# A change to a kernel

A Trainium2 kernel in raw Bass. Each change is traced through the code before it is run; then its result is given, and at the end why.

## The inputs

The reference program's inputs, by name, type and shape:

~~~text
x: float32 [64, 128, 128]
ctx_768: float32 [64, 77, 96]
L0_xattn_Wq: float32 [128, 1024]
L0_xattn_Wk: float32 [96, 1024]
L0_xattn_Wv: float32 [96, 1024]
L0_xattn_Wo: float32 [1024, 128]
L0_xattn_bo: float32 [128]
L0_ffn_w_gate: float32 [512, 128]
L0_ffn_w_up: float32 [512, 128]
L0_ffn_w_down: float32 [128, 512]
~~~

## The kernel

This version passes the check below. Parts that the changes do not touch are left out, as marked.

~~~python
from contextlib import ExitStack
import concourse.bass as bass
from concourse import mybir
F32 = mybir.dt.float32
F32R = mybir.dt.float32r
BF16 = mybir.dt.bfloat16
ALU = mybir.AluOpType
ACT = mybir.ActivationFunctionType
AX = mybir.AxisListType
BATCHES, TOKENS, DIM = 64, 128, 128
KEYS, CTX_DIM = 77, 96
HEADS, HEAD_DIM = 16, 64
HIDDEN = 512
INNER = HEADS * HEAD_DIM
KP = KEYS + 1
KROWS = 128
GROUP = 4
# ... lines 18 to 24 stand in the diff
QMAX = 127.0
TINY = 1e-5
ROUND = 1.5 * 2.0 ** 23
SCALE = HEAD_DIM ** -0.5
S_COLS = (6 * KP, 6 * KP, 4 * KP)
def later(i, n):
    return not isinstance(i, int) or i >= n
def runs(b):
    return not isinstance(b, int) or 0 <= b < BATCHES
def next_group(i):
    return not isinstance(i, int) or i < BATCHES - GROUP
def has_next(i):
    return not isinstance(i, int) or i < BATCHES - 1
def steps(eng, step):
    for i in range(UNROLL):
        step(i, i, i // GROUP, 0)
    with eng.Fori(1, BATCHES // UNROLL - 1) as turn:
        for j in range(UNROLL):
            step(turn * UNROLL + j, j, turn * 2 + j // GROUP, turn)
    for i in range(BATCHES - UNROLL, BATCHES + LAG):
        step(i, i % UNROLL, i // GROUP, i // UNROLL)
def build(nc, x_d, ctx_d, wq_d, wk_d, wv_d, wo_d, bo_d, wf_d, out_d):
    with ExitStack() as stack:
        def sb(name, shape, dt=F32):
            return stack.enter_context(nc.sbuf_tensor(name, shape, dt))
        def bank(name):
            return stack.enter_context(nc.psum_tensor(name, [128, 512], F32))
        def sem(name):
            return stack.enter_context(nc.semaphore(name))
        at_hi = sb("at_hi", [CTX_DIM, HEADS, DIM], F32R)
        at_lo = sb("at_lo", [CTX_DIM, HEADS, DIM], F32R)
        wv_hi = sb("wv_hi", [CTX_DIM, INNER], F32R)
        wv_lo = sb("wv_lo", [CTX_DIM, INNER], F32R)
        wo = sb("wo", [128, INNER // 128, DIM])
        bo = sb("bo", [128, DIM])
        tern = sb("tern", [128, 3, HIDDEN], BF16)
        ident = sb("ident", [128, 128])
        mean_ones = sb("mean_ones", [128, 128])
        minus_half = sb("minus_half", [128, GROUP])
        eps = sb("eps", [128, GROUP])
        wsum = sb("wsum", [128, 3])
        wmean = sb("wmean", [128, 3])
        wscale = sb("wscale", [128, 3])
        wdeq = sb("wdeq", [128, 3])
        x_in = sb("x_in", [128, 2, GROUP, DIM])
        xn = sb("xn", [128, 2, GROUP, DIM])
        xb = sb("xb", [128, 2, GROUP, DIM])
        ctx_in = sb("ctx_in", [CTX_DIM, 2, GROUP, KP])
        ctx_hi = sb("ctx_hi", [CTX_DIM, 2, GROUP, KP], F32R)
        ctx_lo = sb("ctx_lo", [CTX_DIM, 2, GROUP, KP], F32R)
        g_hi = sb("g_hi", [128, 2, GROUP, HEADS * KP], F32R)
        g_lo = sb("g_lo", [128, 2, GROUP, HEADS * KP], F32R)
        out_sb = sb("out_sb", [128, 2, GROUP, DIM])
        bst1 = sb("bst1", [128, 2, GROUP, 6])
        mv1 = sb("mv1", [128, 2, GROUP, 2])
        rstd1 = sb("rstd1", [128, 2, GROUP])
        xt_hi = sb("xt_hi", [128, 2, TOKENS], F32R)
        xt_lo = sb("xt_lo", [128, 2, TOKENS], F32R)
# ... lines 83 to 91 stand in the diff
        mv2 = sb("mv2", [128, 2, 2])
        rstd2 = sb("rstd2", [128, 2])
        x2n = sb("x2n", [128, DIM])
        xmax = sb("xmax", [128, 2])
        xstep = sb("xstep", [128, 2])
        xscale = sb("xscale", [128, 2])
        x2r = sb("x2r", [128, DIM])
        x2t = sb("x2t", [128, TOKENS], BF16)
        fdeq = sb("fdeq", [128, 2, 2])
        hdeq = sb("hdeq", [128, 2])
        hbuf = sb("hbuf", [128, 4, HIDDEN])
        th, gs, hh, hr = (hbuf[:, n, :] for n in range(4))
        hmax = sb("hmax", [128, 2])
        hstep = sb("hstep", [128, 2])
        hscale = sb("hscale", [128, 2])
# ... lines 107 to 113 stand in the diff
        score_ps = stack.enter_context(nc.psum_tensor("score_ps", [128, 3, 512], F32))
# ... lines 115 to 126 stand in the diff
        wk_loaded = sem("wk_loaded")
        wv_loaded = sem("wv_loaded")
        wf_loaded = sem("wf_loaded")
        wo_loaded = sem("wo_loaded")
        bo_loaded = sem("bo_loaded")
        x_loaded = [sem("x_loaded0"), sem("x_loaded1")]
        ctx_loaded = [sem("ctx_loaded0"), sem("ctx_loaded1")]
        out_free = [sem("out_free0"), sem("out_free1")]
        consts = sem("consts")
        ident_ready = sem("ident_ready")
        padded = sem("padded")
        a_ready = sem("a_ready")
        at_hi_done = sem("at_hi_done")
        at_split = sem("at_split")
        wv_hi_done = sem("wv_hi_done")
        wv_split = sem("wv_split")
        wf_summed = sem("wf_summed")
        wmean_ready = sem("wmean_ready")
        wf_step = sem("wf_step")
        tern_ready = sem("tern_ready")
        s_ready = sem("s_ready")
        pt_ready = sem("pt_ready")
        v_ready = sem("v_ready")
        ot_ready = sem("ot_ready")
# ... lines 151 to 157 stand in the diff
        down_ready = sem("down_ready")
        g_ready = sem("g_ready")
        pt_copied = sem("pt_copied")
        v_copied = sem("v_copied")
        ot_copied = sem("ot_copied")
        ht_copied = sem("ht_copied")
        gate_tanh_done = sem("gate_tanh_done")
        h_rounded = sem("h_rounded")
        g_hi_done = sem("g_hi_done")
# ... lines 167 to 174 stand in the diff
        hmax_done = sem("hmax_done")
        hstep_done = sem("hstep_done")
        hscale_done = sem("hscale_done")
        bst2_done = sem("bst2_done")
        mv2_done = sem("mv2_done")
        x2n_done = sem("x2n_done")
        xmax_done = sem("xmax_done")
        xstep_done = sem("xstep_done")
        xscale_done = sem("xscale_done")
        x2r_done = sem("x2r_done")
        x2t_copied = sem("x2t_copied")
        xt_hi_done = sem("xt_hi_done")
        xt_split = sem("xt_split")
        y_added = sem("y_added")
        down_added = sem("down_added")
        ctx_hi_done = sem("ctx_hi_done")
        ctx_split = sem("ctx_split")
# ... lines 192 to 197 stand in the diff
        xn_done = sem("xn_done")
        xb_done = sem("xb_done")
        var2_done = sem("var2_done")
        rstd2_done = sem("rstd2_done")
        fdeq_done = sem("fdeq_done")
        hdeq_done = sem("hdeq_done")
        ddeq_done = sem("ddeq_done")
        block = stack.enter_context(nc.Block())
        @block.sync
        def _(sp):
            def load_group(g, p):
                sp.dma_start(x_in[:, p, :, :], x_d[:, bass.ds(g * GROUP, GROUP), :]).then_inc(x_loaded[p], 16)
                sp.dma_start(ctx_in[:, p, :, :], ctx_d[:, bass.ds(g * GROUP, GROUP), :]).then_inc(ctx_loaded[p], 16)
            def load_over(g, p):
                sp.wait_ge(xb_done, g - 1)
                sp.wait_ge(ctx_split, g - 1)
                load_group(g, p)
            def store_group(g, p):
                sp.wait_ge(down_added, g * GROUP + GROUP)
# ... lines 217 to 220 left out
            sp.dma_start(wk_raw, wk_d).then_inc(wk_loaded, 16)
            load_group(0, 0)
            sp.dma_start(wv_raw, wv_d).then_inc(wv_loaded, 16)
            sp.dma_start(bo[:, :], bo_d.broadcast_to([128, DIM])).then_inc(bo_loaded, 16)
            sp.dma_start(wf_raw, wf_d).then_inc(wf_loaded, 16)
            sp.dma_start(wo[:, :, :], wo_d).then_inc(wo_loaded, 16)
# ... lines 227 to 238 left out
        def _(pool):
            pool.memset(ident[:, :], 0.0).then_inc(consts, 1)
            pool.memset(mean_ones[:, :], 1.0 / (DIM * HIDDEN)).then_inc(consts, 1)
# ... lines 242 to 244 left out
            pool.affine_select(out=ident[:, :], in_=ident[:, :], compare_op=ALU.not_equal, fill=1.0,
                               base=0, pattern=[[-1, 128]], channel_multiplier=1).then_inc(ident_ready, 1)
            def norm_group(g, p):
                pool.wait_ge(mv1_done, g * GROUP + GROUP)
                pool.tensor_tensor(rstd1[:, p, :], mv1[:, p, :, 1], eps[:, :], ALU.add).then_inc(var1_done, 1)
                pool.wait_ge(var1_done, g + 1)
                pool.tensor_tensor(rstd1[:, p, :], rstd1[:, p, :], minus_half[:, :], ALU.pow)\
                    .then_inc(rstd1_done, 1)
                pool.wait_ge(rstd1_done, g + 1)
                whole = [128, GROUP, DIM]
                pool.tensor_tensor(xn[:, p, :, :], x_in[:, p, :, :], mv1[:, p, :, 0:1].broadcast_to(whole),
                                   ALU.subtract).then_inc(xc_done, 1)
                pool.wait_ge(xc_done, g + 1)
                pool.tensor_tensor(xn[:, p, :, :], xn[:, p, :, :], rstd1[:, p, :].unsqueeze(2).broadcast_to(whole),
                                   ALU.mult).then_inc(xn_done, 1)
            def add_bias(p):
                pool.tensor_tensor(xb[:, p, :, :], x_in[:, p, :, :],
                                   bo[:, :].unsqueeze(1).broadcast_to([128, GROUP, DIM]), ALU.add)\
# ... lines 263 to 272 stand in the diff
            def step(i, j, g, turn):
                k, p = j % GROUP, (j // GROUP) % 2
                b, q = i - 3, (j - 3) % 2
                if runs(b):
                    pool.wait_ge(mv2_done, b + 1)
                    pool.tensor_tensor(rstd2[:, q:q + 1], mv2[:, q, 1:2], eps[:, 0:1], ALU.add).then_inc(var2_done, 1)
                    pool.wait_ge(var2_done, b + 1)
                    pool.tensor_tensor(rstd2[:, q:q + 1], rstd2[:, q:q + 1], minus_half[:, 0:1], ALU.pow)\
                        .then_inc(rstd2_done, 1)
                if k == 0 and next_group(i):
                    norm_group(g + 1, 1 - p)
                if k == 2 and next_group(i):
                    if later(i, GROUP):
                        pool.wait_ge(y_added, i - 2)
                    add_bias(1 - p)
                if runs(b):
                    pool.wait_ge(xstep_done, b + 1)
                    if later(i, 5):
                        pool.wait_ge(up_used, b - 1)
                    pool.tensor_tensor(fdeq[:, q, :], wdeq[:, 0:2], xstep[:, q:q + 1].broadcast_to([128, 2]), ALU.mult)\
                        .then_inc(fdeq_done, 1)
                    pool.wait_ge(fdeq_done, b + 1)
                    pool.tensor_tensor(hdeq[:, q:q + 1], fdeq[:, q, 0:1], fdeq[:, q, 1:2], ALU.mult)\
                        .then_inc(hdeq_done, 1)
                b, q = i - 4, j % 2
                if runs(b):
                    pool.wait_ge(hstep_done, b + 1)
                    if later(i, 6):
# ... lines 301 to 306 stand in the diff
            for c in range(HEADS // HC):
                act.wait_ge(a_ready, c + 1)
                act.activation(at_hi[:, c * HC:(c + 1) * HC, :], a_bank(c)[0:CTX_DIM, :]
# ... lines 310 to 316 stand in the diff
                               .rearrange("p (b k) -> p b k", b=GROUP), ACT.Copy).then_inc(g_hi_done, 1)
            for h in range(HEADS):
                copy_g(h, 0, h)
            def step(i, j, g, turn):
                k, p = j % GROUP, (j // GROUP) % 2
                def copy_pt(c):
                    b = i - 1
                    if runs(b):
                        act.wait_ge(pt_ready, b * CHUNKS + c + 1)
                        act.activation(prob_t[0:KP, c * HC:(c + 1) * HC, :], copy_bank(f"pt{c}", j)[0:KP, :]
                                       .rearrange("p (h t) -> p h t", h=HC), ACT.Copy).then_inc(pt_copied, 1)
                def copy_next_g(n):
                    if next_group(i):
                        copy_g(i * GROUP + HEADS + n, 1 - p, k * HC + n)
# ... lines 331 to 364 stand in the diff
                if runs(i - 3):
                    q = (j - 3) % 2
                    act.wait_ge(gate_ready, i - 2)
                    act.wait_ge(fdeq_done, i - 2)
                    act.activation(th, copy_bank("gate", j)[:, :], ACT.Tanh, scale=fdeq[:, q, 0:1])\
                        .then_inc(gate_tanh_done, 1)
            steps(act, step)
        @block.vector
        def _(dve):
            def split_ctx(g, p, loads):
                dve.wait_ge(ctx_loaded[p], loads * 16)
# ... lines 376 to 387 left out
            def split_g(n, p, h):
                dve.wait_ge(g_hi_done, n + 1)
                lo, hi = (t[:, p, :, h * KP:(h + 1) * KP] for t in (g_lo, g_hi))
                dve.tensor_tensor(lo, g_ps[:, 0:GROUP * KP].rearrange("p (b k) -> p b k", b=GROUP),
                                  hi.bitcast(F32), ALU.subtract).then_inc(g_split, 1)
            def split_xt(b, use_bank, q):
                dve.wait_ge(xnt_ready, b + 1)
                dve.tensor_copy(xt_hi[:, q, :], use_bank[:, 0:TOKENS]).then_inc(xt_hi_done, 1)
                dve.wait_ge(xt_hi_done, b + 1)
                dve.tensor_tensor(xt_lo[:, q, :], use_bank[:, 0:TOKENS], xt_hi[:, q, :].bitcast(F32),
                                  ALU.subtract).then_inc(xt_split, 1)
            split_ctx(0, 0, 1)
            stats_group(0, 0, 1)
            for c in range(HEADS // HC):
                dve.wait_ge(at_hi_done, c + 1)
                hs = slice(c * HC, (c + 1) * HC)
                dve.scalar_tensor_tensor(at_lo[:, hs, :], a_bank(c)[0:CTX_DIM, :]
                                         .rearrange("p (h d) -> p h d", h=HC), SCALE,
                                         at_hi[:, hs, :].bitcast(F32), ALU.mult, ALU.subtract).then_inc(at_split, 1)
            dve.wait_ge(wv_hi_done, 1)
            dve.tensor_tensor(wv_lo[:, :], wv_raw, wv_hi[:, :].bitcast(F32), ALU.subtract).then_inc(wv_split, 1)
            split_xt(0, vec_bank("xnt", -1), 0)
            dve.wait_ge(wf_loaded, 16)
            dve.tensor_reduce(out=wsum[:, :], in_=wf_raw, axis=AX.X, op=ALU.add, apply_absolute_value=True)\
                .then_inc(wf_summed, 1)
# ... lines 413 to 419 stand in the diff
            dve.tensor_copy(wdeq[:, 1:3], wmean[:, 1:3]).then_inc(wf_step, 1)
            dve.wait_ge(wf_step, 4)
            for a in range(3):
                dve.tensor_scalar(wf_raw[:, a, :], wf_raw[:, a, :], wscale[:, a:a + 1], ROUND,
                                  ALU.mult, ALU.add).then_inc(wf_step, 1)
            dve.wait_ge(wf_step, 7)
            dve.tensor_scalar(wf_raw, wf_raw, -ROUND, 1.0, ALU.add, ALU.min).then_inc(wf_step, 1)
            dve.wait_ge(wf_step, 8)
            dve.tensor_scalar(tern[:, :, :], wf_raw, -1.0, None, ALU.max).then_inc(tern_ready, 1)
            def step(i, j, g, turn):
                k, p, q = j % GROUP, (j // GROUP) % 2, j % 2
                def h_silu():
                    dve.wait_ge(gate_tanh_done, i - 3)
                    dve.scalar_tensor_tensor(gs, th, 1.0, copy_bank("gate", j - 1)[:, :],
                                             ALU.add, ALU.mult).then_inc(gate_used, 1)
                def h_times_up():
                    dve.wait_ge(gate_used, i - 3)
                    dve.wait_ge(up_ready, i - 3)
                    dve.wait_ge(hdeq_done, i - 3)
                    dve.scalar_tensor_tensor(hh, vec_bank("up", j - 1)[:, :], hdeq[:, q:q + 1], gs,
                                             ALU.mult, ALU.mult).then_inc(up_used, 1)
                def h_max():
                    dve.wait_ge(up_used, i - 3)
                    dve.tensor_reduce(out=hmax[:, q:q + 1], in_=hh, axis=AX.X, op=ALU.max,
                                      apply_absolute_value=True).then_inc(hmax_done, 1)
                def h_step():
                    dve.wait_ge(hmax_done, i - 3)
                    dve.tensor_scalar(hstep[:, q:q + 1], hmax[:, q:q + 1], TINY, 1.0 / QMAX,
                                      ALU.max, ALU.mult).then_inc(hstep_done, 1)
                def h_scale():
                    dve.wait_ge(hstep_done, i - 3)
                    dve.reciprocal(hscale[:, q:q + 1], hstep[:, q:q + 1]).then_inc(hscale_done, 1)
                r = (j - 3) % 2
                def x2_stats():
                    dve.wait_ge(y_added, i - 2)
                    dve.bn_stats(bst2[:, r, :], x1[:, (j - 3) % GROUP, :]).then_inc(bst2_done, 1)
# ... lines 456 to 459 left out
                def x2_norm():
                    dve.wait_ge(rstd2_done, i - 2)
                    dve.tensor_scalar(x2n[:, :], x1[:, (j - 3) % GROUP, :], mv2[:, r, 0:1], rstd2[:, r:r + 1],
                                      ALU.subtract, ALU.mult).then_inc(x2n_done, 1)
                def x2_max():
                    dve.wait_ge(x2n_done, i - 2)
                    dve.tensor_reduce(out=xmax[:, r:r + 1], in_=x2n[:, :], axis=AX.X, op=ALU.max,
                                      apply_absolute_value=True).then_inc(xmax_done, 1)
                def x2_step():
                    dve.wait_ge(xmax_done, i - 2)
                    dve.tensor_scalar(xstep[:, r:r + 1], xmax[:, r:r + 1], TINY, 1.0 / QMAX,
                                      ALU.max, ALU.mult).then_inc(xstep_done, 1)
                def x2_scale():
                    dve.wait_ge(xstep_done, i - 2)
                    dve.reciprocal(xscale[:, r:r + 1], xstep[:, r:r + 1]).then_inc(xscale_done, 1)
                def x2_round():
                    dve.wait_ge(xscale_done, i - 2)
                    dve.tensor_scalar(x2r[:, :], x2n[:, :], xscale[:, r:r + 1], ROUND,
                                      ALU.mult, ALU.add).then_inc(x2r_done, 1)
                def s_part(n):
                    if n == 0:
                        ps = score_ps[:, 0:2, 0:6 * KP].rearrange("p c (h k) -> p c h k", k=KP)[:, :, :, 0:KEYS]
                        mx = rowmax[:, q, 0:12].rearrange("p (c h) -> p c h", c=2)
                        pr = prob[:, q, 0:12, 0:KEYS].rearrange("p (c h) k -> p c h k", c=2)
                        return ps, mx, mx.unsqueeze(3).broadcast_to([128, 2, 6, KEYS]), pr
                    ps = score_ps[:, 2, 0:4 * KP].rearrange("p (h k) -> p h k", k=KP)[:, :, 0:KEYS]
                    mx = rowmax[:, q, 12:HEADS]
                    return ps, mx, mx.unsqueeze(2).broadcast_to([128, 4, KEYS]), prob[:, q, 12:HEADS, 0:KEYS]
                def s_max(n):
                    ps, mx, _, _ = s_part(n)
                    dve.wait_ge(s_ready, i * 2 + n + 1)
                    dve.tensor_reduce(out=mx, in_=ps, axis=AX.X, op=ALU.max).then_inc(max_done, 1)
                def s_shift(n):
# ... lines 493 to 580 stand in the diff
                    if k == 0:
                        dve.wait_ge(out_free[1 - p], (turn + j // GROUP) * 16)
                    dve.scalar_tensor_tensor(out_sb[:, 1 - p, k, :], vec_bank("down", j)[:, 0:DIM], ddeq[:, q:q + 1],
                                             x1[:, k, :], ALU.mult, ALU.add).then_inc(down_added, 1)
            steps(dve, step)
        @block.tensor
        def _(pe):
            pe.wait_ge(wq_loaded, 16)
            pe.wait_ge(wk_loaded, 16)
            for c in range(HEADS // HC):
                for n in range(HC):
                    h = c * HC + n
                    last = pe.matmul(a_bank(c)[0:CTX_DIM, n * DIM:(n + 1) * DIM], wk_raw[:, h, :], wq_raw[:, h, :],
                                     start=True, stop=True)
                last.then_inc(a_ready, 1)
            def transpose_xn(b, p, k, bank_):
                pe.transpose(bank_[:, 0:TOKENS], xn[:, p, k, :], ident[:, :]).then_inc(xnt_ready, 1)
            def make_g(n, p, h):
                if later(n, 1):
                    pe.wait_ge(g_split, n)
                out = g_ps[:, 0:GROUP * KP]
                hi, lo = (t[:, p, :, :].rearrange("p b k -> p (b k)") for t in (ctx_hi, ctx_lo))
                pe.matmul(out, at_hi[:, h, :], hi, start=True, stop=False)
                pe.matmul(out, at_hi[:, h, :], lo, start=False, stop=False)
                pe.matmul(out, at_lo[:, h, :], hi, start=False, stop=True).then_inc(g_ready, 1)
            pe.wait_ge(ident_ready, 1)
            pe.wait_ge(xn_done, 1)
            transpose_xn(0, 0, 0, vec_bank("xnt", -1))
            pe.wait_ge(ctx_split, 1)
            pe.wait_ge(at_split, HEADS // HC)
# ... lines 611 to 666 stand in the diff
                            pe.wait_ge(ctx_split, g + 2)
                        make_g(i * GROUP + HEADS + n, 1 - p, k * HC + n)
                def make_v(n):
                    if runs(i):
                        copy_free(f"v{n}")
                        out = copy_bank(f"v{n}", j)[0:KP, :]
                        hi, lo = (t[:, p, k, :] for t in (ctx_hi, ctx_lo))
                        cols = slice(n * 512, (n + 1) * 512)
                        pe.matmul(out, hi, wv_hi[:, cols], start=True, stop=False)
                        pe.matmul(out, hi, wv_lo[:, cols], start=False, stop=False)
                        pe.matmul(out, lo, wv_hi[:, cols], start=False, stop=True).then_inc(v_ready, 1)
                if runs(i):
                    pe.wait_ge(xt_split, i + 1)
                    pe.wait_ge(g_split, g * HEADS + HEADS)
                    if later(i, 1):
                        pe.wait_ge(s_shifted, i * 2)
                    at = 0
                    for c, cols in enumerate(S_COLS):
                        out = score_ps[:, c, 0:cols]
                        hi, lo = (t[:, p, k, at:at + cols] for t in (g_hi, g_lo))
                        pe.matmul(out, xt_hi[:, q, :], hi, start=True, stop=False)
                        pe.matmul(out, xt_hi[:, q, :], lo, start=False, stop=False)
                        last = pe.matmul(out, xt_lo[:, q, :], hi, start=False, stop=True)
# ... lines 690 to 730 stand in the diff
                    for m in range(4):
# ... lines 732 to 747 stand in the diff
                    pe.wait_ge(x2t_copied, i - 2)
# ... lines 749 to 767 stand in the diff
                    for m in range(4):
                        last = pe.matmul(vec_bank("down", j)[:, 0:DIM], ht[:, m * 128:(m + 1) * 128],
                                         tern[:, 2, m * 128:(m + 1) * 128], start=(m == 0), stop=(m == 3))
                    last.then_inc(down_ready, 1)
            steps(pe, step)
def kernel(x, ctx_768, L0_xattn_Wq, L0_xattn_Wk, L0_xattn_Wv, L0_xattn_Wo, L0_xattn_bo,
           L0_ffn_w_gate, L0_ffn_w_up, L0_ffn_w_down):
    import numpy as np
    from concourse import bacc
    from concourse.bass_utils import run_bass_kernel_spmd
    def arr(a):
        return np.asarray(a)
    ctx = np.zeros((CTX_DIM, BATCHES, KP), np.float32)
    ctx[:, :, :KEYS] = arr(ctx_768).transpose(2, 0, 1)
    arrays = {
        "x": arr(x).transpose(1, 0, 2),
        "ctx": ctx,
        "wq": arr(L0_xattn_Wq).reshape(DIM, HEADS, HEAD_DIM).transpose(2, 1, 0),
        "wk": arr(L0_xattn_Wk).reshape(CTX_DIM, HEADS, HEAD_DIM).transpose(2, 1, 0),
        "wv": arr(L0_xattn_Wv),
        "wo": arr(L0_xattn_Wo).reshape(INNER // 128, 128, DIM).transpose(1, 0, 2),
        "bo": arr(L0_xattn_bo).reshape(1, DIM),
        "wf": np.stack([arr(L0_ffn_w_gate).T, arr(L0_ffn_w_up).T,
                        arr(L0_ffn_w_down).T.reshape(HIDDEN // 128, 128, DIM).transpose(1, 0, 2)
                        .reshape(128, HIDDEN)], axis=1),
# ... lines 793 to 796 left out
    out = nc.dram_tensor("out_dram", (128, BATCHES, DIM), F32, kind="ExternalOutput").ap()
# ... lines 798 to 800 left out
~~~

## The check

Each version is built for the chip and then run in the instruction-level simulator with its race detector on. The run must end, and the outputs must be finite and agree with the reference within bounds. A version can fail by a data race, a semaphore race, a deadlock, NaN or inf, wrong values, a read of memory that it has not written, or a refusal by the build. The simulator fills memory that was never written with NaN and refuses most reads of bytes that still belong to an earlier tile.

## Change 1, to the kernel above

~~~diff
--- before.py
+++ after.py
@@ -18,7 +18,6 @@
 GROUPS = BATCHES // GROUP
 UNROLL = 2 * GROUP
 LAG = 4
-OD = HEAD_DIM + 1
 HC = 4
 CHUNKS = HEADS // HC
 EPS = 1e-5
@@ -83,9 +82,9 @@
         rowmax = sb("rowmax", [128, 2, HEADS])
         prob = sb("prob", [128, 2, HEADS, KP])
         prob_t = sb("prob_t", [KROWS, HEADS, TOKENS])
-        val = sb("val", [KROWS, 2, HEADS, OD])
-        orcp = sb("orcp", [128, 2, HEADS])
-        o_sb = sb("o_sb", [128, 2, INNER])
+        rowsum = sb("rowsum", [128, 2, HEADS])
+        rowrcp = sb("rowrcp", [128, 2, HEADS])
+        val = sb("val", [KROWS, 2, INNER])
         ot_sb = sb("ot_sb", [128, INNER])
         x1 = sb("x1", [128, GROUP, DIM])
         bst2 = sb("bst2", [128, 2, 6])
@@ -107,7 +106,7 @@
         ddeq = sb("ddeq", [128, 2])
         ht = sb("ht", [128, HIDDEN], BF16)
         wq_raw = prob_t[0:HEAD_DIM, :, :]
-        wk_raw = o_sb[0:HEAD_DIM, :, :].rearrange("p a n -> p (a n)")[:, 0:HEADS * CTX_DIM]\
+        wk_raw = val[0:HEAD_DIM, :, :].rearrange("p a n -> p (a n)")[:, 0:HEADS * CTX_DIM]\
             .rearrange("p (h d) -> p h d", h=HEADS)
         wv_raw = ot_sb[0:CTX_DIM, :]
         wf_raw = hbuf[:, 0:3, :]
@@ -115,12 +114,12 @@
         copy_ps = [bank("copy_ps0"), bank("copy_ps1")]
         vec_ps = [bank("vec_ps0"), bank("vec_ps1")]
         g_ps = bank("g_ps")
-        COPY_USES = ["pt0", "pt1", "pt2", "pt3", "v0", "v1", "ot0", "ot1", "ht", "gate"]
-        VEC_USES = ["o0", "o1", "o2", "o3", "x2t", "xnt", "y", "up", "down"]
+        COPY_USES = ["pt0", "pt1", "pt2", "pt3", "v0", "ot0", "v1", "ot1", "ht", "gate"]
+        VEC_USES = ["y", "x2t", "xnt", "up", "down"]
         def copy_bank(use, j):
             return copy_ps[(COPY_USES.index(use) + j * len(COPY_USES)) % 2]
         def a_bank(c):
-            return (copy_ps[0], copy_ps[1], vec_ps[1], g_ps)[c]
+            return (copy_ps[0], copy_ps[1], vec_ps[0], g_ps)[c]
         def vec_bank(use, j):
             return vec_ps[(VEC_USES.index(use) + j * len(VEC_USES)) % 2]
         wq_loaded = sem("wq_loaded")
@@ -151,7 +150,6 @@
         ht_ready = sem("ht_ready")
         gate_ready = sem("gate_ready")
         up_ready = sem("up_ready")
-        o_ready = sem("o_ready")
         x2t_ready = sem("x2t_ready")
         xnt_ready = sem("xnt_ready")
         y_ready = sem("y_ready")
@@ -167,8 +165,8 @@
         exp_done = sem("exp_done")
         max_done = sem("max_done")
         s_shifted = sem("s_shifted")
-        den_done = sem("den_done")
-        o_scaled = sem("o_scaled")
+        sum_done = sem("sum_done")
+        rcp_done = sem("rcp_done")
         g_split = sem("g_split")
         gate_used = sem("gate_used")
         up_used = sem("up_used")
@@ -192,6 +190,7 @@
         bst_seen = sem("bst_seen")
         bst1_done = sem("bst1_done")
         mv1_done = sem("mv1_done")
+        p_ready = sem("p_ready")
         var1_done = sem("var1_done")
         rstd1_done = sem("rstd1_done")
         xc_done = sem("xc_done")
@@ -263,10 +262,8 @@
                     .then_inc(xb_done, 1)
             norm_group(0, 0)
             pool.memset(prob[:, :, :, :], 0.0).then_inc(padded, 1)
-            pool.memset(val[:, :, :, :], 0.0).then_inc(padded, 1)
-            pool.wait_ge(padded, 2)
-            pool.memset(val[:, :, :, HEAD_DIM:OD], 1.0).then_inc(padded, 1)
             pool.wait_ge(a_ready, HEADS // HC)
+            pool.memset(val[:, :, :], 0.0).then_inc(padded, 1)
             pool.memset(prob_t[:, :, :], 0.0).then_inc(padded, 1)
             pool.wait_ge(bo_loaded, 16)
             add_bias(0)
@@ -301,6 +298,12 @@
                         pool.wait_ge(down_added, b - 1)
                     pool.tensor_tensor(ddeq[:, q:q + 1], wdeq[:, 2:3], hstep[:, q:q + 1], ALU.mult)\
                         .then_inc(ddeq_done, 1)
+                if runs(i):
+                    for n, (h0, h1) in enumerate(((0, 12), (12, HEADS))):
+                        part = prob[:, j % 2, h0:h1, 0:KEYS]
+                        pool.wait_ge(rcp_done, i * 2 + n + 1)
+                        pool.tensor_tensor(part, part, rowrcp[:, j % 2, h0:h1].unsqueeze(2)
+                                           .broadcast_to([128, h1 - h0, KEYS]), ALU.mult).then_inc(p_ready, 1)
             steps(pool, step)
         @block.scalar
         def _(act):
@@ -310,7 +313,7 @@
                                .rearrange("p (h d) -> p h d", h=HC), ACT.Copy, scale=SCALE).then_inc(at_hi_done, 1)
             act.wait_ge(wv_loaded, 16)
             act.activation(wv_hi[:, :], wv_raw, ACT.Copy).then_inc(wv_hi_done, 1)
-            act.wait_ge(padded, 4)
+            act.wait_ge(padded, 3)
             def copy_g(n, p, h):
                 act.wait_ge(g_ready, n + 1)
                 act.activation(g_hi[:, p, :, h * KP:(h + 1) * KP], g_ps[:, 0:GROUP * KP]
@@ -331,34 +334,37 @@
                 def copy_v(n):
                     if runs(i):
                         act.wait_ge(v_ready, i * 2 + n + 1)
-                        act.activation(val[0:KP, j % 2, n * 8:(n + 1) * 8, 0:HEAD_DIM], copy_bank(f"v{n}", j)[0:KP, :]
-                                       .rearrange("p (h d) -> p h d", d=HEAD_DIM), ACT.Copy).then_inc(v_copied, 1)
+                        act.activation(val[0:KP, j % 2, n * 512:(n + 1) * 512], copy_bank(f"v{n}", j)[0:KP, :],
+                                       ACT.Copy).then_inc(v_copied, 1)
                 def exp_scores(n, h0, h1):
                     if runs(i):
                         act.wait_ge(s_shifted, i * 2 + n + 1)
                         part = prob[:, j % 2, h0:h1, 0:KEYS]
                         act.activation(part, part, ACT.Exp).then_inc(exp_done, 1)
+                def copy_ot(n):
+                    b = i - 1
+                    if runs(b):
+                        act.wait_ge(ot_ready, b * 2 + n + 1)
+                        act.activation(ot_sb[:, n * 512:(n + 1) * 512], copy_bank(f"ot{n}", j)[:, :], ACT.Copy)\
+                            .then_inc(ot_copied, 1)
+                exp_scores(0, 0, 12)
                 copy_pt(0)
                 copy_pt(1)
+                exp_scores(1, 12, HEADS)
                 copy_next_g(0)
                 copy_pt(2)
-                copy_next_g(1)
                 copy_pt(3)
                 if runs(i - 4):
                     q = j % 2
                     act.wait_ge(hscale_done, i - 3)
                     act.activation(hr, hh, ACT.Copy, scale=hscale[:, q:q + 1], bias=ROUND).then_inc(h_rounded, 1)
+                copy_next_g(1)
+                copy_v(0)
+                copy_ot(0)
                 copy_next_g(2)
-                exp_scores(0, 0, 12)
-                copy_v(0)
-                exp_scores(1, 12, HEADS)
                 copy_v(1)
+                copy_ot(1)
                 copy_next_g(3)
-                if runs(i - 2):
-                    for n in range(2):
-                        act.wait_ge(ot_ready, (i - 2) * 2 + n + 1)
-                        act.activation(ot_sb[:, n * 512:(n + 1) * 512], copy_bank(f"ot{n}", j)[:, :], ACT.Copy)\
-                            .then_inc(ot_copied, 1)
                 if runs(i - 4):
                     act.wait_ge(ht_ready, i - 3)
                     act.activation(ht[:, :], copy_bank("ht", j)[:, :], ACT.Copy, bias=-ROUND).then_inc(ht_copied, 1)
@@ -413,7 +419,7 @@
             for h in range(HEADS):
                 split_g(h, 0, h)
             dve.wait_ge(wmean_ready, 1)
-            dve.tensor_scalar(wmean[:, :], vec_ps[1][:, 0:3], TINY, None, ALU.max).then_inc(wf_step, 1)
+            dve.tensor_scalar(wmean[:, :], vec_ps[0][:, 0:3], TINY, None, ALU.max).then_inc(wf_step, 1)
             dve.wait_ge(wf_step, 1)
             dve.reciprocal(wscale[:, :], wmean[:, :]).then_inc(wf_step, 1)
             dve.tensor_scalar(wdeq[:, 0:1], wmean[:, 0:1], 0.5, None, ALU.mult).then_inc(wf_step, 1)
@@ -493,88 +499,77 @@
                     ps, _, mx_b, pr = s_part(n)
                     dve.wait_ge(max_done, i * 2 + n + 1)
                     dve.tensor_tensor(pr, ps, mx_b, ALU.subtract).then_inc(s_shifted, 1)
-                def o_den(c):
-                    dve.wait_ge(o_ready, (i - 1) * CHUNKS + c + 1)
-                    o = vec_bank(f"o{c}", j)[:, 0:HC * OD].rearrange("p (h d) -> p h d", d=OD)
-                    dve.reciprocal(orcp[:, (j - 1) % 2, c * HC:(c + 1) * HC], o[:, :, HEAD_DIM]).then_inc(den_done, 1)
-                def o_scale(c):
-                    o = vec_bank(f"o{c}", j)[:, 0:HC * OD].rearrange("p (h d) -> p h d", d=OD)
-                    dve.wait_ge(den_done, (i - 1) * CHUNKS + c + 1)
-                    dve.tensor_tensor(o_sb[:, (j - 1) % 2, c * HC * HEAD_DIM:(c + 1) * HC * HEAD_DIM]
-                                      .rearrange("p (h d) -> p h d", d=HEAD_DIM), o[:, :, 0:HEAD_DIM],
-                                      orcp[:, (j - 1) % 2, c * HC:(c + 1) * HC].unsqueeze(2)
-                                      .broadcast_to([128, HC, HEAD_DIM]), ALU.mult).then_inc(o_scaled, 1)
+                def s_sum(n, h0, h1):
+                    dve.wait_ge(exp_done, i * 2 + n + 1)
+                    dve.tensor_reduce(out=rowsum[:, q, h0:h1], in_=prob[:, q, h0:h1, 0:KEYS], axis=AX.X,
+                                      op=ALU.add).then_inc(sum_done, 1)
+                def s_reciprocal(n, h0, h1):
+                    dve.wait_ge(sum_done, i * 2 + n + 1)
+                    dve.reciprocal(rowrcp[:, q, h0:h1], rowsum[:, q, h0:h1]).then_inc(rcp_done, 1)
                 def split_next_g(n):
                     if next_group(i):
                         split_g(i * GROUP + HEADS + n, 1 - p, k * HC + n)
-                hidden, second, scores, values = runs(i - 4), runs(i - 3), runs(i), runs(i - 1)
+                hidden, second, scores = runs(i - 4), runs(i - 3), runs(i)
+                if hidden:
+                    h_silu()
+                    h_times_up()
                 if k == 0 and next_group(i):
                     if later(i, 1):
                         dve.wait_ge(v_ready, i * 2)
                     split_ctx(g + 1, 1 - p, turn + j // GROUP + 1)
+                if scores:
+                    s_max(0)
+                    s_shift(0)
+                if runs(i - 2):
+                    dve.wait_ge(y_ready, i - 1)
+                    dve.wait_ge(xb_done, turn * 2 + (j - 2) // GROUP + 1)
+                    dve.tensor_tensor(x1[:, (j - 2) % GROUP, :], vec_bank("y", j)[:, 0:DIM],
+                                      xb[:, ((j - 2) // GROUP) % 2, (j - 2) % GROUP, :], ALU.add)\
+                        .then_inc(y_added, 1)
+                if scores:
+                    s_max(1)
                 if second:
                     x2_stats()
-                if hidden:
-                    h_silu()
+                if scores:
+                    s_shift(1)
                 if second:
                     x2_mean()
                 if hidden:
-                    h_times_up()
-                if scores:
-                    s_max(0)
-                    s_shift(0)
-                if scores:
-                    s_max(1)
+                    h_max()
+                split_next_g(0)
+                if hidden:
+                    h_step()
                 if second:
                     x2_norm()
+                if hidden:
+                    h_scale()
                 if scores:
-                    s_shift(1)
-                if hidden:
-                    h_max()
-                split_next_g(0)
+                    s_sum(0, 0, 12)
                 if second:
                     x2_max()
-                if hidden:
-                    h_step()
-                if values:
-                    o_den(0)
-                if hidden:
-                    h_scale()
-                if values:
-                    o_scale(0)
+                if scores:
+                    s_reciprocal(0, 0, 12)
+                split_next_g(1)
                 if second:
                     x2_step()
-                split_next_g(1)
+                if scores:
+                    s_sum(1, 12, HEADS)
                 if second:
                     x2_scale()
-                if values:
-                    o_den(1)
+                if scores:
+                    s_reciprocal(1, 12, HEADS)
                 if second:
                     x2_round()
-                if values:
-                    o_scale(1)
-                split_next_g(2)
-                if values:
-                    o_den(2)
                 if k == 0 and next_group(i):
                     stats_group(g + 1, 1 - p, turn + j // GROUP + 1)
-                if values:
-                    o_scale(2)
-                    o_den(3)
-                    o_scale(3)
-                split_next_g(3)
+                split_next_g(2)
                 if second:
                     dve.wait_ge(x2t_ready, i - 2)
                     dve.tensor_scalar(x2t[:, :], vec_bank("x2t", j)[:, 0:TOKENS], -ROUND, None, ALU.add)\
                         .then_inc(x2t_copied, 1)
                 if has_next(i):
                     split_xt(i + 1, vec_bank("xnt", j), (j + 1) % 2)
-                if runs(i - 2):
-                    dve.wait_ge(y_ready, i - 1)
-                    dve.wait_ge(xb_done, turn * 2 + (j - 2) // GROUP + 1)
-                    dve.tensor_tensor(x1[:, (j - 2) % GROUP, :], vec_bank("y", j)[:, 0:DIM],
-                                      xb[:, ((j - 2) // GROUP) % 2, (j - 2) % GROUP, :], ALU.add)\
-                        .then_inc(y_added, 1)
+                split_next_g(3)
                 if hidden:
                     dve.wait_ge(down_ready, i - 3)
                     dve.wait_ge(ddeq_done, i - 3)
@@ -611,56 +606,50 @@
             for h in range(HEADS):
                 make_g(h, 0, h)
             pe.wait_ge(wf_summed, 1)
-            pe.matmul(vec_ps[1][:, 0:3], mean_ones[:, :], wsum[:, :], start=True, stop=True).then_inc(wmean_ready, 1)
+            pe.matmul(vec_ps[0][:, 0:3], mean_ones[:, :], wsum[:, :], start=True, stop=True).then_inc(wmean_ready, 1)
             pe.wait_ge(wv_split, 1)
             pe.wait_ge(wf_step, 1)
             def step(i, j, g, turn):
                 k, p, q = j % GROUP, (j // GROUP) % 2, j % 2
                 def copy_free(use):
                     b = i - 1
-                    if use in ("pt2", "pt3", "v0", "v1") and runs(b):
-                        pe.wait_ge(pt_copied, b * CHUNKS + {"pt2": 1, "pt3": 2, "v0": 3, "v1": 4}[use])
-                    elif use in ("ot0", "ot1") and runs(i):
-                        pe.wait_ge(v_copied, i * 2 + {"ot0": 1, "ot1": 2}[use])
-                    elif use in ("ot0", "ot1") and runs(b):
-                        pe.wait_ge(pt_copied, b * CHUNKS + {"ot0": 3, "ot1": 4}[use])
-                    elif use in ("ht", "gate") and runs(i - 2):
-                        pe.wait_ge(ot_copied, (i - 2) * 2 + {"ht": 1, "gate": 2}[use])
-                    elif use in ("pt0", "ot0", "ht") and later(i, 5):
+                    if use in ("pt2", "pt3", "v0", "ot0") and runs(b):
+                        pe.wait_ge(pt_copied, b * CHUNKS + {"pt2": 1, "pt3": 2, "v0": 3, "ot0": 4}[use])
+                    elif use == "ot1":
+                        pe.wait_ge(ot_copied, b * 2 + 1)
+                    elif use == "v1":
+                        pe.wait_ge(v_copied, i * 2 + 1)
+                    elif use == "ht" and runs(i):
+                        pe.wait_ge(v_copied, i * 2 + 2)
+                    elif use == "ht" and runs(b):
+                        pe.wait_ge(pt_copied, b * CHUNKS + 3)
+                    elif use == "gate" and runs(b):
+                        pe.wait_ge(ot_copied, b * 2 + 2)
+                    elif use in ("pt0", "ht") and later(i, 5):
                         pe.wait_ge(ht_copied, i - 4)
-                    elif use in ("pt1", "ot1", "gate") and later(i, 4):
+                    elif use in ("pt1", "gate") and later(i, 4):
                         pe.wait_ge(gate_used, i - 3)
                 def transpose_p(c):
                     b = i - 1
                     if runs(b):
                         copy_free(f"pt{c}")
-                        pe.wait_ge(exp_done, b * 2 + (1 if c < 3 else 2))
+                        pe.wait_ge(p_ready, b * 2 + (1 if c < 3 else 2))
                         for n in range(HC):
                             last = pe.transpose(copy_bank(f"pt{c}", j)[0:KP, n * TOKENS:(n + 1) * TOKENS],
                                                 prob[:, (j - 1) % 2, c * HC + n, :], ident[:, :])
                         last.then_inc(pt_ready, 1)
-                def values(c):
+                def values(n):
                     b = i - 1
                     if runs(b):
-                        if c >= 2:
-                            pe.wait_ge(o_scaled, b * CHUNKS + c - 1)
-                        elif c == 0 and later(i, 4):
-                            pe.wait_ge(up_used, i - 3)
-                        elif c == 0:
-                            pe.wait_ge(xt_split, i + 1)
-                        elif later(i, 5):
-                            pe.wait_ge(down_added, i - 4)
-                        elif later(i, 3):
-                            pe.wait_ge(y_added, i - 2)
-                        elif later(i, 2):
-                            pe.wait_ge(o_scaled, (i - 2) * CHUNKS + 3)
-                        pe.wait_ge(pt_copied, b * CHUNKS + c + 1)
-                        pe.wait_ge(v_copied, b * 2 + (1 if c < 2 else 2))
-                        for n in range(HC):
-                            h = c * HC + n
-                            last = pe.matmul(vec_bank(f"o{c}", j)[:, n * OD:(n + 1) * OD], prob_t[:, h, :],
-                                             val[:, (j - 1) % 2, h, :], start=True, stop=True)
-                        last.then_inc(o_ready, 1)
+                        copy_free(f"ot{n}")
+                        pe.wait_ge(pt_copied, b * CHUNKS + 2 * n + 2)
+                        pe.wait_ge(v_copied, b * 2 + n + 1)
+                        for h in range(n * 8, n * 8 + 8):
+                            at, cols = h % 2 * HEAD_DIM, slice(h % 8 // 2 * TOKENS, (h % 8 // 2 + 1) * TOKENS)
+                            last = pe.matmul(copy_bank(f"ot{n}", j)[at:at + HEAD_DIM, cols],
+                                             val[:, (j - 1) % 2, h * HEAD_DIM:(h + 1) * HEAD_DIM],
+                                             prob_t[:, h, :], start=True, stop=True)
+                        last.then_inc(ot_ready, 1)
                 def make_next_g(n):
                     if next_group(i):
                         if n == 0:
@@ -690,41 +679,38 @@
                         if c > 0:
                             last.then_inc(s_ready, 1)
                         at += cols
+                if runs(i - 2):
+                    if later(i, 4):
+                        pe.wait_ge(up_used, i - 3)
+                    if not later(i, 3):
+                        pe.wait_ge(wo_loaded, 16)
+                    pe.wait_ge(ot_copied, (i - 2) * 2 + 2)
+                    for c in range(INNER // 128):
+                        last = pe.matmul(vec_bank("y", j)[:, 0:DIM], ot_sb[:, c * 128:(c + 1) * 128], wo[:, c, :],
+                                         start=(c == 0), stop=(c == INNER // 128 - 1))
+                    last.then_inc(y_ready, 1)
                 transpose_p(0)
                 transpose_p(1)
                 make_next_g(0)
+                transpose_p(2)
+                transpose_p(3)
+                make_next_g(1)
+                make_v(0)
                 values(0)
-                transpose_p(2)
+                make_next_g(2)
+                make_v(1)
                 values(1)
-                make_next_g(1)
-                transpose_p(3)
-                values(2)
-                make_next_g(2)
-                make_v(0)
-                values(3)
-                make_v(1)
-                make_next_g(3)
-                if runs(i - 2):
-                    pe.wait_ge(o_scaled, (i - 2) * CHUNKS + 4)
-                    for n in range(2):
-                        copy_free(f"ot{n}")
-                        for m in range(4):
-                            c = n * 4 + m
-                            last = pe.transpose(copy_bank(f"ot{n}", j)[:, m * TOKENS:(m + 1) * TOKENS],
-                                                o_sb[:, q, c * 128:(c + 1) * 128], ident[:, :])
-                        last.then_inc(ot_ready, 1)
                 if runs(i - 3):
-                    if runs(i - 1):
-                        pe.wait_ge(o_scaled, (i - 1) * CHUNKS + 3)
-                    else:
-                        pe.wait_ge(up_used, i - 3)
+                    if later(i, 5):
+                        pe.wait_ge(down_added, i - 4)
                     pe.wait_ge(x2r_done, i - 2)
                     pe.transpose(vec_bank("x2t", j)[:, 0:TOKENS], x2r[:, :], ident[:, :]).then_inc(x2t_ready, 1)
                 if has_next(i):
-                    if later(i, 1):
-                        pe.wait_ge(o_scaled, (i - 1) * CHUNKS + 4)
+                    if later(i, 2):
+                        pe.wait_ge(y_added, i - 1)
                     pe.wait_ge(xn_done, turn * 2 + (j + 1) // GROUP + 1)
                     transpose_xn(i + 1, ((j + 1) // GROUP) % 2, (j + 1) % GROUP, vec_bank("xnt", j))
+                make_next_g(3)
                 if runs(i - 4):
                     copy_free("ht")
                     pe.wait_ge(h_rounded, i - 3)
@@ -732,16 +718,6 @@
                         last = pe.transpose(copy_bank("ht", j)[:, m * TOKENS:(m + 1) * TOKENS],
                                             hr[:, m * 128:(m + 1) * 128], ident[:, :])
                     last.then_inc(ht_ready, 1)
-                if runs(i - 2):
-                    if runs(i - 3):
-                        pe.wait_ge(x2t_copied, i - 2)
-                    if not later(i, 3):
-                        pe.wait_ge(wo_loaded, 16)
-                    pe.wait_ge(ot_copied, (i - 2) * 2 + 2)
-                    for c in range(INNER // 128):
-                        last = pe.matmul(vec_bank("y", j)[:, 0:DIM], ot_sb[:, c * 128:(c + 1) * 128], wo[:, c, :],
-                                         start=(c == 0), stop=(c == INNER // 128 - 1))
-                    last.then_inc(y_ready, 1)
                 if runs(i - 3):
                     if not later(i, 4):
                         pe.wait_ge(tern_ready, 1)
@@ -749,19 +725,13 @@
                     copy_free("gate")
                     pe.matmul(copy_bank("gate", j)[:, :], x2t[:, :], tern[:, 0, :], start=True, stop=True)\
                         .then_inc(gate_ready, 1)
-                    if has_next(i):
-                        pe.wait_ge(xt_split, i + 2)
-                    elif runs(i - 1):
-                        pe.wait_ge(o_scaled, (i - 1) * CHUNKS + 4)
-                    else:
-                        pe.wait_ge(down_added, i - 4)
                     pe.matmul(vec_bank("up", j)[:, :], x2t[:, :], tern[:, 1, :], start=True, stop=True)\
                         .then_inc(up_ready, 1)
                 if runs(i - 4):
-                    if runs(i - 2):
+                    if has_next(i):
+                        pe.wait_ge(xt_split, i + 2)
+                    elif runs(i - 2):
                         pe.wait_ge(y_added, i - 1)
-                    elif runs(i - 3):
-                        pe.wait_ge(x2t_copied, i - 2)
                     else:
                         pe.wait_ge(up_used, i - 3)
                     pe.wait_ge(ht_copied, i - 3)
~~~

### Trace

1. Hunks in order.
 - `OD` goes.
 - `val` becomes `[KROWS, 2, INNER]`; `rowsum` and `rowrcp` come in; `o_sb` and `orcp` go; `wk_raw` now aliases `val`.
 - `COPY_USES` swaps v1 and ot0; `VEC_USES` shrinks to five; `a_bank(2)` and wmean move to `vec_ps[0]`.
 - Semaphores `o_ready`, `den_done`, `o_scaled` go; `sum_done`, `rcp_done`, `p_ready` arrive.
 - Pool has three `padded` increments and now scales `prob`.
 - ACT is reordered, with `copy_ot` for batch i-1.
 - DVE gains `s_sum` and `s_reciprocal`, moves the y add early, and moves `split_next_g(3)` after `split_xt`.
 - PE gets new `copy_free` rules, `values` writes ot directly, y moves early, and `make_next_g(3)` moves after the xnt transpose.

2. Setup aliases. `wk_raw` takes rows 0-63 and 1536 of 2048 columns of `val`. `pool.memset(val...)` and the `prob_t` memset both follow `pool.wait_ge(a_ready, HEADS // HC)`, so the A matmuls have finished reading `wk_raw` and `wq_raw`. ACT waits for `padded` 3, and there are exactly three increments. DVE's first write of `prob` needs `s_ready`, whose matmuls need `g_split` 16, which needs ACT's `g_hi_done` after that wait. Rows 78-127 of `val` and `prob_t`, and column 77 of `prob`, therefore hold zeros.

3. Legality and layout of `values`. Stationary `val[:, slot, 64 columns]` gives 64 output partitions starting at 0 or 64; moving `prob_t[:, h, :]` gives 128 columns. Head h lands at partitions 64*(h%2), chunk n*4 + h%8//2, which matches `wo` row h*64+d. The Trainium skill's PSUM page says a start flag clears written bits by bank and quadrant without touching data; each of these matmuls is a complete group, so clearing a neighbour's bits costs nothing. Pool's new multiply touches only SBUF.

4. VEC banks. The order y, x2t, xnt, up, down alternates banks, five per trip. y(i) replaces up(i-1): `up_used` i-3 counts batch i-4. x2t(i) replaces down(i-1): `down_added` i-4. xnt(i) replaces y(i): `y_added` i-1. up(i) replaces x2t(i): `x2t_copied` i-2. down(i) replaces xnt(i): `xt_split` i+2.
 First trips: xnt(-1) has index 2-5=-3, bank 1; wmean is in bank 0 and `wf_step` 1 covers it before xnt(0). y(2) follows xnt(0) in bank 0, covered by `xt_split` 2 in trip 1. x2t(3) follows xnt(2), covered by `xt_split` 4 in the trip 3 scores.
 Last trips: down(64) needs `y_added` 63, down(66) needs `up_used` 63, down(67) needs 64, the read of up(66). All close.

5. COPY banks. Ten uses, so parity is fixed: bank 0 holds pt0, pt2, v0, v1, ht; bank 1 holds pt1, pt3, ot0, ot1, gate. Within a trip: v0 waits `pt_copied` 3, ot0 waits 4, v1 waits `v_copied` 2i+1, ot1 waits the first ot copy, ht waits `v_copied` 2i+2, gate waits the second ot copy. At i=65 ht waits `ht_copied` 61, the copy of ht(64). These close.

6. pt0 in early trips: what precedes it in bank 0? ht(i-1) exists only from i-1 = 4. For i = 1 to 4 the predecessor is v1(i-1). The only rule naming pt0 is `elif use in ("pt0", "ht") and later(i, 5)`, so `copy_free("pt0")` issues nothing there. Does another wait carry the order?
 For i = 2, 3, 4, y runs first and waits `ot_copied` (i-2)*2+2, the `copy_ot(1)` of ACT trip i-1, which sits after `copy_v(1)` of that trip. Those trips are ordered.
 At i = 1, `runs(i - 2)` is false and no y is issued, so this trip must be followed further.

7. Trip 1 on PE before pt0, in order: `pe.wait_ge(xt_split, i + 1)` = 2, `g_split` 16, `s_shifted` 2, the score matmuls, then `pe.wait_ge(p_ready, ...)` = 1. Before that, trip 0 ended with `make_next_g(3)`, which waits `g_split` 19.
 ACT's trip 0 is exp 0, exp 1, next_g 0, next_g 1, `copy_v(0)`, next_g 2, `copy_v(1)`, next_g 3. Does any of PE's waits need `copy_v(1)`?
 - `g_split` 19 is split n=18, from next_g 2, which is ahead of `copy_v(1)`.
 - `s_shifted` 2 depends on scores only.
 - `p_ready` 1 comes from `rcp_done` 1, `sum_done` 1, `exp_done` 1, the first ACT op of the trip. Pool's `norm_group(1)` ahead of it needs only `mv1_done` 8 from DVE's stats, which follow split 1.
 - `xt_split` 2 is `split_xt(1)`, which DVE now issues before `split_next_g(3)`. It is behind split 2 (next_g 2) and behind PE's own xnt transpose, and neither waits for ACT to finish v1.
 `g_split` 20, which does imply next_g 3 and so `copy_v(1)`, is first waited for by `make_next_g(0)` in trip 1, after pt0 and pt1.

8. Did the old order close the same place? Before, `split_next_g(3)` stood ahead of `split_xt`, so `xt_split` 2 implied `g_hi_done` 20, which ACT reaches after its v copies. Moving that line removed the chain. ACT's `copy_v(1)` of batch 0 reads `copy_ps[0]` rows 0-77 while PE's `transpose_p(0)` of trip 1 may write the same rows. PE's own order puts v1 ahead of pt0 but says nothing of ACT's read. The Trainium skill's PSUM page has engines running unsynchronised here, with a same bank and quadrant access as a collision. Finding: an unordered read and write.

9. Remaining places. pt1: at i=2 and i=3 its predecessor ot1 is covered by y's `ot_copied`; at i=4 `gate_used` 1 covers gate(3). `ot_sb` is rewritten only after ot matmuls that PE issues behind y; matmuls complete in program order per the Trainium skill's TensorE page. `prob` slot reuse in trip i+2 follows its transposes through `s_ready`. `rowrcp` slot reuse follows `p_ready` through PE. `wv_raw` under `ot_sb` is finished by `wv_split`.

10. Deadlock check on a middle trip. ACT's exp 0 needs DVE's shift 0; DVE's y add needs PE's y, which needs `up_used` i-3, issued at the head of the DVE trip. split 1 needs hr, whose `hscale` comes earlier on DVE. Pool's `p_ready` for batch i-1 was issued in trip i-1. `x2_norm` needs Pool's rstd2, ahead of `norm_group`. No cycle appears.

11. Weighing: the only fault found is the missing order between v1(0)'s copy and pt0(1) in `copy_ps[0]`. It exists in the dependency structure on every run, though timing may often keep the two apart. Values would probably be right where the copy wins. A race detector should be expected to report it in trip 1.

Verdict before the run: it fails with a data race (chance of passing: 12 in 100).

### Result

The version failed with a data race.

~~~text
PsumBankConflict: PSUM bank conflict (core 0): PE WRITE(copy_ps0) and the earlier Activation READ(copy_ps0) both use PSUM bank 3, partitions 0-31, and nothing orders them: the earlier instruction is Activation instruction #28 and engine PE is only synchronized with Activation instructions through #27.
Prior Instruction I-755 : ACT Activation wait:S[v_ready]>=2 out=[dt.float32@val_set+512:[[2048, 78], [1, 512]]] in=[dt.float32@copy_ps0_set:[[512, 78], [1, 512]], 0, 1, 0] func=ActivationFunctionType.Copy  update:S[v_copied]++1
Current Instruction I-3748 :  PE Matmult wait:S[p_ready]>=1 out=[dt.float32@copy_ps0_set:[[512, 78], [1, 128]]] in=[dt.float32@ident_set:[[128, 128], [1, 128]], dt.float32@prob_set:[[2496, 128], [1, 78]]] start_tensor_calc=True stop_tensor_calc=True is_transpose=True tile_size=(128, 128) tile_position=(0, 0) 
~~~

## Trying a fix

Steps 6 to 8 found this: `pe.wait_ge(p_ready, ...)` at 1 guards the `pt0` transpose of trip 1, while ACT's `copy_v(1)`, waiting `v_ready` 2, still reads `copy_ps0`. `copy_free("pt0")` must supply `v_copied` 2i through trip 4; later trips have `ht_copied`.

~~~diff
--- before.py
+++ after.py
@@ -628,4 +628,6 @@
                     elif use in ("pt0", "ht") and later(i, 5):
                         pe.wait_ge(ht_copied, i - 4)
+                    elif use == "pt0":
+                        pe.wait_ge(v_copied, i * 2)
                     elif use in ("pt1", "gate") and later(i, 4):
                         pe.wait_ge(gate_used, i - 3)
~~~

In trips 1 to 4 the new wait counts both value copies of every earlier batch, so `pt0` follows the last read of its bank. `copy_v(1)` of trip i-1 needs only work that PE issued before that trip's end, so no cycle arises. The next `v_copied` increment needs a `make_v` behind the wait, so the count is safe. A recount of the other bank handovers closes; a second hidden fault remains the main risk. Chance of passing: 88 in 100.

The patched version passed the check.

The patched version passed the check, with its race detector on, and was not run on a chip. The patch cures the fault. "must supply `v_copied` 2i through trip 4" is too wide: only trip 1 lacks the order, since y's `ot_copied` wait covers trips 2 to 4, as step 6 found. There the wait is redundant. In trip 1 it makes pt0 wait for the last value copy, which is the order that was missing.

## Why change 1 failed

The Trainium skill's PSUM page gives the rule: two engines on one bank and quadrant need an order between them. By that page an overlap on a chip raises `PSUM_COLLISION` and corrupts the read; whether the two would overlap in time there was not measured.

Before the change pt0 followed v0 and pt1 followed v1 in trip 1. The wait on `split_xt`, then behind `split_next_g(3)`, covered both copies.

The trace in hindsight. The verdict before the run was right. Step 7 decided it by following PE's waits ahead of pt0 in trip 1 and finding that they stop just short of `copy_v(1)`. Step 8 named the lost chain correctly, and step 6 rightly limited the gap to i=1.

The failing run settles only this pair; the bank hand-overs of steps 4 and 5 and the deadlock check of step 10 rest on the code and on the patched version's pass.

To carry over. When a change reorders uses of alternating PSUM banks or moves a wait's producer, check for every trip, first and last ones included, which other engine last read or wrote the same quadrants of the bank, and whether some wait still implies that this access is complete.
